# A change to a kernel

A Trainium2 kernel in raw Bass. Each change is traced through the code before it is run; then its result is given, and at the end why.

## The inputs

The reference program's inputs, by name, type and shape:

~~~text
x: float32 [64, 32, 128]
ctx_1024: float32 [64, 257, 128]
L0_xattn_wq: float32 [128, 1024]
L0_xattn_wk: float32 [128, 1024]
L0_xattn_wv: float32 [128, 1024]
L0_xattn_wo: float32 [1024, 128]
L0_xattn_bo: float32 [128]
L0_xattn_w1: float32 [128, 512]
L0_xattn_b1: float32 [512]
L0_xattn_w2: float32 [512, 128]
L0_xattn_b2: float32 [128]
L0_xattn_ln1_g: float32 [128]
L0_xattn_ln1_b: float32 [128]
L0_xattn_ln2_g: float32 [128]
L0_xattn_ln2_b: float32 [128]
L0_attn_Wq: float32 [8, 16, 128, 64]
L0_attn_bq: float32 [8, 16, 64]
L0_attn_Wk: float32 [8, 16, 128, 64]
L0_attn_bk: float32 [8, 16, 64]
L0_attn_Wv: float32 [8, 16, 128, 64]
L0_attn_bv: float32 [8, 16, 64]
L0_attn_Wo: float32 [8, 1024, 128]
L0_attn_bo: float32 [8, 128]
L0_attn_ln1_s: float32 [8, 128]
L0_attn_ln1_b: float32 [8, 128]
L0_attn_W1: float32 [8, 128, 512]
L0_attn_b1: float32 [8, 512]
L0_attn_W2: float32 [8, 512, 128]
L0_attn_b2: float32 [8, 128]
L0_attn_ln2_s: float32 [8, 128]
L0_attn_ln2_b: float32 [8, 128]
L0_ffn_w_gate: float32 [512, 128]
L0_ffn_w_up: float32 [512, 128]
L0_ffn_w_down: float32 [128, 512]
L1_xattn_Wq: float32 [128, 128]
L1_xattn_Wk: float32 [128, 128]
L1_xattn_Wv: float32 [128, 128]
L1_xattn_Wp: float32 [128, 128]
L1_xattn_focusing_factor: float32 []
L1_attn_Wq: float32 [128, 128]
L1_attn_Wk: float32 [128, 128]
L1_attn_Wv: float32 [128, 128]
L1_ffn_router_w: float32 [128, 8]
L1_ffn_gate_proj: float32 [8, 128, 352]
L1_ffn_up_proj: float32 [8, 128, 352]
L1_ffn_down_proj: float32 [8, 352, 128]
~~~

## The kernel

This version passes the check below. Parts that the changes do not touch are left out, as marked.

~~~python
from contextlib import ExitStack, contextmanager
import numpy as np
import concourse.bass as bass
from concourse import mybir
P = 128
B, S, D = 64, 32, 128
TOK = B * S
HALF = TOK // 2
BANK = 512
F32 = mybir.dt.float32
BF16 = mybir.dt.bfloat16
F32R = mybir.dt.float32r
ACT = mybir.ActivationFunctionType
ALU = mybir.AluOpType
AX_X = mybir.AxisListType.X
# ... lines 16 to 35 left out
def wait_past(eng, sem, value):
    if isinstance(value, int) and value <= 0:
        return
    eng.wait_ge(sem, value)
# ... lines 40 to 43 left out
class Chain:
    def __init__(self, eng, sem, base=0):
        self.eng, self.sem, self.base, self.n = eng, sem, base, 0
    def done(self, ins):
        ins.then_inc(self.sem, 1)
        self.n += 1
        self.eng.wait_ge(self.sem, self.base + self.n)
def bcast(ap, n):
    return ap.unsqueeze(2).broadcast_to([ap.shape[0], ap.shape[1], n])
def by_batch(ap):
    return ap.rearrange("p (b s) -> p b s", s=S)
def layernorm_all(nc, sems, ones, eps, src, dst, psum, tmp, loads=None):
    mean_ready, centred, squared, var_ready, rstd_ready, chain, done = sems
    parts = TOK // BANK
# ... lines 58 to 104 left out
def l0_attention(nc, x_in, consts, layers_dram):
    with ExitStack() as ctx:
        def sb(name, shape, dt=F32):
            return ctx.enter_context(nc.sbuf_tensor("a_" + name, shape, dt))
        sem = ctx.enter_context(semaphores(nc, "a_"))
        ones, eps5, eps6 = consts["mean"], consts["eps5"], consts["eps6"]
        tile_q, tile_k, tile_v, tile_t = (ctx.enter_context(nc.psum_tensor(f"a_ps{i}", [P, HALF], F32))
# ... lines 112 to 134 left out
        q_ready, k_ready, v_ready = sem("q_ready"), sem("k_ready"), sem("v_ready")
# ... lines 136 to 165 left out
        with nc.Block() as block:
# ... lines 167 to 174 left out
                def project(n, par, half, u, part):
                    tile, free, ready = ((tile_q, q_parts, q_ready), (tile_k, k_feat, k_ready),
                                         (tile_v, kv_prod, v_ready))[part]
                    wait_past(pe, free, n)
                    for j in range(2):
                        t0 = half * HALF + j * BANK
                        last = nc.tensor.matmul(bank(tile, j), col(par, part * HK + u * P, P),
                                                x[:, t0:t0 + BANK], start=True, stop=True)
                    last.then_inc(ready, 1)
# ... lines 184 to 333 left out
            def _(act):
# ... lines 335 to 366 left out
                def gelu_hidden(v, par):
                    wait_ahead(act, w2_done, v)
                    for c, tile in enumerate(UP_TILES):
                        act.wait_ge(hid_ready, 4 * v + c + 1)
                        nc.scalar.activation(hid[:, c, :], tile[:, :], ACT.Gelu_apprx_tanh,
                                             bias=bias(par, C_BF1 + c)).then_inc(hid_gelu, 1)
# ... lines 373 to 421 left out
                def tail_alone(v, par):
# ... lines 423 to 431 left out
                    def gelu_out_part(j):
                        wait_ahead(act, wo_done, v + 1 + j)
                        nc.scalar.activation(bank(g, j), bank(tile_t, j), ACT.Gelu_apprx_tanh,
                                             bias=bias(par, C_BO)).then_inc(gelu_done, 1)
                    def gelu_hidden_part(j):
                        for c in range(FCH):
                            act.wait_ge(hid_ready, 4 * v + 4 * j + c + 1)
                            nc.scalar.activation(bank(hid[:, c, :], j), bank(LAST_UP_TILES[c], j), ACT.Gelu_apprx_tanh,
                                                 bias=bias(par, C_BF1 + c)).then_inc(hid_gelu, 1)
                    def gelu_down_part(j):
                        wait_ahead(act, normed, 2 * v + 1 + j)
                        wait_ahead(act, w2_done, v + 1 + j)
                        nc.scalar.activation(bank(g, j), bank(tile_t, j), ACT.Gelu_apprx_tanh,
                                             bias=bias(par, C_BF2)).then_inc(gelu_done, 1)
# ... lines 446 to 468 left out
            def _(dve):
# ... lines 470 to 604 left out
                def tail_alone(v, par):
                    parts = [slice(j * BANK, (j + 1) * BANK) for j in range(2)]
# ... lines 607 to 643 left out
TILES = TOK // P
ROUND = 1.5 * 2.0 ** 23
def l0_ffn(nc, x_in, consts, dram):
    with ExitStack() as ctx:
        def sb(name, shape, dt=F32):
            return ctx.enter_context(nc.sbuf_tensor("f_" + name, shape, dt))
        sem = ctx.enter_context(semaphores(nc, "f_"))
        ones, ident, eps5 = consts["mean"], consts["ident"], consts["eps5"]
        banks = [ctx.enter_context(nc.psum_tensor(f"f_ps{i}", [P, HALF], F32)) for i in range(4)]
        xn = sb("xn", [P, TOK])
# ... lines 654 to 659 left out
        wt = sb("wt", [P, 3, FF], BF16)
# ... lines 661 to 669 left out
        scale = sb("scale", [P, TILES])
        back = sb("back", [P, TILES])
# ... lines 672 to 679 left out
        chain, wsum_done, wsum_read = sem("chain"), sem("wsum_done"), sem("wsum_read")
# ... lines 681 to 683 left out
        with nc.Block() as block:
            @block.tensor
            def _(pe):
# ... lines 687 to 692 left out
                turned = banks[3][:, :].bitcast(BF16).rearrange("p (t c) -> p t c", c=P)
# ... lines 694 to 697 left out
            def _(act):
                act.wait_ge(xq_turned, 1)
                turned = banks[3][:, :].bitcast(BF16).rearrange("p (t c) -> p t c", c=P)
# ... lines 701 to 738 left out
        with nc.Block() as block:
            @block.tensor
            def _(pe):
# ... lines 742 to 748 left out
                with pe.Fori(0, TILES // 2) as i:
                    for b in range(2):
                        pe.wait_ge(h_quant, 2 * i + (b + 1))
                        turned = banks[2][:, b * FF:(b + 1) * FF].bitcast(BF16)
# ... lines 753 to 767 left out
            def _(act):
                with act.Fori(0, TILES // 2) as i:
                    for b in range(2):
# ... lines 771 to 773 left out
                        nc.scalar.activation(gate[:, b, :], banks[b][:, 0:FF], ACT.Silu,
                                             scale=gback[:, bass.ds(t, 1)]).then_inc(gated, 1)
# ... lines 776 to 822 left out
def pack_ffn(a):
    down = a["L0_ffn_w_down"].T.reshape(FCH, P, D).transpose(1, 0, 2).reshape(P, 1, FF)
    return {"ffnw": np.ascontiguousarray(np.concatenate(
        [a["L0_ffn_w_gate"].T.reshape(P, 1, FF), a["L0_ffn_w_up"].T.reshape(P, 1, FF), down], axis=1))}
EXPERTS = 8
# ... lines 828 to 839 left out
def l1_moe(nc, x_in, consts, dram):
    with ExitStack() as ctx:
        def sb(name, shape, dt=F32):
            return ctx.enter_context(nc.sbuf_tensor("m_" + name, shape, dt))
        sem = ctx.enter_context(semaphores(nc, "m_"))
        ones, ident, eps5 = consts["mean"], consts["ident"], consts["eps5"]
        tile_g, tile_u, tile_o, tile_w = banks = [ctx.enter_context(nc.psum_tensor(f"m_ps{i}", [P, HALF], F32))
                                                  for i in range(4)]
        xn = sb("xn", [P, TOK])
# ... lines 849 to 861 left out
        beats = sb("beats", [P, TILES, EXPERTS])
        red = sb("red", [P, TILES])
        wt = sb("wt", [EXPERTS, TOK])
# ... lines 865 to 872 left out
        scores, chain, shifted, exped = (sem(n) for n in ("scores", "chain", "shifted", "exped"))
# ... lines 874 to 932 left out
        with nc.Block() as block:
# ... lines 934 to 941 left out
            def _(pe):
# ... lines 943 to 947 left out
                def spread(k, par, half):
# ... lines 949 to 976 left out
                def down(k, par, half):
# ... lines 978 to 1039 left out
            def _(dve):
# ... lines 1041 to 1059 left out
                def down(k, par, half):
# ... lines 1061 to 1071 left out
def pack_moe(a):
    down = np.zeros((EXPERTS, 3 * P, D), np.float32)
    down[:, :EF] = a["L1_ffn_down_proj"]
    down = down.reshape(EXPERTS, 3, P, D).transpose(0, 2, 1, 3).reshape(EXPERTS, P, 3 * D)
# ... lines 1076 to 1088 left out
def l1_attention(nc, x_in, consts, dram):
    with ExitStack() as ctx:
        def sb(name, shape, dt=F32):
            return ctx.enter_context(nc.sbuf_tensor("t_" + name, shape, dt))
        sem = ctx.enter_context(semaphores(nc, "t_"))
        ones, eps5 = consts["mean"], consts["eps5"]
        xn = sb("xn", [P, TOK])
# ... lines 1096 to 1099 left out
        with ExitStack() as inner:
            def sbi(name, shape, dt=F32):
                return inner.enter_context(nc.sbuf_tensor("t_" + name, shape, dt))
# ... lines 1103 to 1111 left out
            with ExitStack() as pctx:
                banks = [pctx.enter_context(nc.psum_tensor(f"t_ps{i}", [P, HALF], F32)) for i in range(4)]
# ... lines 1114 to 1116 left out
                projected, kept, stored, spread, cleared = (sem(n) for n in ("projected", "kept", "stored", "spread", "cleared"))
# ... lines 1118 to 1154 left out
            with ExitStack() as pctx:
# ... lines 1156 to 1167 left out
                def rows_of(ap):
                    return ap[:, :].rearrange("p (n j t) -> p n j t", j=HEADS, t=2)
# ... lines 1170 to 1173 left out
                with nc.Block() as block:
# ... lines 1175 to 1204 left out
                    def _(act):
                        def exponentials(i):
                            act.wait_ge(shifted, i + 1)
                            nc.scalar.activation(prob[:, :], prob[:, :], ACT.Exp).then_inc(exped, 1)
# ... lines 1209 to 1254 left out
        with ExitStack() as pctx:
            banks = [pctx.enter_context(nc.psum_tensor(f"t_pn{i}", [P, HALF], F32)) for i in range(4)]
            mu = sb("mu", [P, B])
            y_ready, y_mean, y_centred, y_squared, y_var = (sem(n) for n in ("y_ready", "y_mean", "y_centred", "y_squared", "y_var"))
            chain, var_sum, rstd_done, out_done = (sem(n) for n in ("chain", "var_sum", "rstd_done", "out_done"))
# ... lines 1260 to 1327 left out
LGROUPS = 4
KCH = 4
U_SLOTS = ((0, 1), (0, 2))
Y_SLOTS = ((0, 1), (2, 0), (1, 2))
def q_phase(nc, sem, x_in, consts, dram, w, w_loaded, vec, q_res, qn, wvo, wk_hi, wk_lo):
    with ExitStack() as inner:
        def sbi(name, shape, dt=F32):
            return inner.enter_context(nc.sbuf_tensor("x_" + name, shape, dt))
        ones, ident, eps5, back8 = consts["mean"], consts["ident"], consts["eps5"], consts["ln256"]
        banks = [inner.enter_context(nc.psum_tensor(f"x_pa{i}", [P, HALF], F32)) for i in range(4)]
# ... lines 1338 to 1343 left out
        qs = sbi("qs", [P, 2, HALF])
# ... lines 1345 to 1352 left out
        vl = sbi("vl", [P, 2 * LGROUPS, D])
# ... lines 1354 to 1360 left out
        for k, (src, dst) in enumerate(((x_in, q_res), (q_res, xq))):
# ... lines 1362 to 1372 left out
        with nc.Block() as block:
# ... lines 1374 to 1521 left out
            def _(dve):
# ... lines 1523 to 1529 left out
                def scale(t):
# ... lines 1531 to 1572 left out
                for g in range(LGROUPS):
                    wait_past(dve, zl_ready, g - 1)
                    for half in range(2):
                        dve.wait_ge(own_ready, 2 * g + (half + 1))
                        nc.vector.tensor_tensor(s_own[:, g % 2, half, :].rearrange("p (b s) -> p b s", s=S),
                                                own_ps[g % 2][:, half * BANK:(half + 1) * BANK].rearrange("p (b s) -> p b s", s=S),
                                                bcast(w[:, X_MASK:X_MASK + 16], S), ALU.mult).then_inc(own_done, 1)
# ... lines 1580 to 1582 left out
def context_loop(nc, sem, consts, dram, w, vec, q_res, qn, wvo, wk_hi, wk_lo):
    with ExitStack() as inner:
        def sbi(name, shape, dt=F32):
            return inner.enter_context(nc.sbuf_tensor("x_" + name, shape, dt))
        def bank_of(name):
            return inner.enter_context(nc.psum_tensor("x_b_" + name, [P, BANK], F32))
# ... lines 1589 to 1627 left out
        with nc.Block() as block:
# ... lines 1629 to 1636 left out
            def _(pool):
                gb = w[:, X_G:X_G + D].unsqueeze(1).broadcast_to([P, CT, D])
                bb = w[:, X_B:X_B + D].unsqueeze(1).broadcast_to([P, CT, D])
                for j in range(pairs):
                    pool.wait_ge(x_done, j + 1)
                    for e in range(2):
                        b = 2 * j + e
                        wait_past(pool, y_ready, b - 5)
# ... lines 1645 to 1648 left out
            def _(pe):
                def turn(b):
# ... lines 1651 to 1654 left out
                    last.then_inc(turned, 1)
                def keys(b, c):
# ... lines 1657 to 1662 left out
                    last.then_inc(k_ready, 1)
# ... lines 1664 to 1670 left out
                def outputs(b, i):
# ... lines 1672 to 1674 left out
                    if i == CT - 1:
                        ins.then_inc(y_ready, 1)
# ... lines 1677 to 1725 left out
            def _(act):
                nc.scalar.preload_act_table_set(LOG_EXP)
                def inverse_std(j):
                    act.wait_ge(mv_done, j + 1)
                    nc.scalar.activation(rstd[:, :], mv[:, :, 1], ACT.Ln, bias=eps5).then_inc(rv_log, 1)
                    act.wait_ge(rv_log, j + 1)
                    nc.scalar.activation(rstd[:, :], rstd[:, :], ACT.Exp, scale=-0.5).then_inc(r_done, 1)
                def turn(b):
                    act.wait_ge(turned, b + 1)
                    wait_past(act, a_ready, CT * (b - 3))
                    nc.scalar.activation(kt_hi[:, b % 4, :], b_turn[:, 0:CT * P], ACT.Copy).then_inc(kt_high, 1)
                def square(b, c):
                    n = KCH * b + c
                    act.wait_ge(k_ready, n + 1)
                    wait_past(act, n_summed, n - 1)
                    nc.scalar.activation(sqk[:, n % 2, :], b_k[n % 2][:, :], ACT.Square).then_inc(k_squared, 1)
                def inverse_norm(b):
                    act.wait_ge(n_kept, b + 1)
                    nc.scalar.activation(rn[:, b % 4, :], rn[:, b % 4, :], ACT.Ln, scale=NORM_SCALE).then_inc(n_log, 1)
                    act.wait_ge(n_log, b + 1)
                    nc.scalar.activation(rn[:, b % 4, :], rn[:, b % 4, :], ACT.Exp, scale=-0.5, bias=back8).then_inc(rn_done, 1)
                def high(n):
                    G, r = n // 4, n % 4
                    wait_past(act, a_ready, CT * (GB * (G - 1) + 4))
                    for par in range(2):
                        act.wait_ge(u_ready, 2 * n + 2)
                        nc.scalar.activation(u_hi[:, u_quarters(G), 4 * r + par:4 * r + 4:2, :].rearrange("p q h t -> p h q t"),
                                             b_u[par][:, :].rearrange("p (h q t) -> p h q t", h=2, q=2), ACT.Copy).then_inc(u_high, 1)
                def keep(b):
                    act.wait_ge(y_ready, b + 1)
                    wait_past(act, z_ready, b // GB - 1 + b % GB // 4)
                    nc.scalar.activation(yg[:, y_slot(b), :, q_tok(b)], b_y[:, :].rearrange("p (h s) -> p h s", s=S),
                                         ACT.Copy).then_inc(y_kept, 1)
# ... lines 1759 to 1784 left out
            def _(dve):
# ... lines 1786 to 1805 left out
                def norm(b, c):
                    n = KCH * b + c
                    dve.wait_ge(k_squared, n + 1)
                    nc.vector.tensor_reduce(rn[:, b % 4, 8 * c:8 * c + 8], sqk[:, n % 2, :].rearrange("p (h d) -> p h d", d=XDH),
                                            AX_X, ALU.add).then_inc(n_summed, 1)
# ... lines 1811 to 1813 left out
                def weigh(b, i):
                    dve.wait_ge(rn_done, b + 1)
                    wait_past(dve, y_ready, b)
                    dve.wait_ge(a_ready, CT * b + i + 1)
                    nc.vector.tensor_tensor(sc[:, i, :].rearrange("p (h s) -> p h s", s=S), b_a[i][:, :].rearrange("p (h s) -> p h s", s=S),
                                            bcast(rn[:, b % 4, XH * i:XH * (i + 1)], S), ALU.mult).then_inc(sc_done, 1)
# ... lines 1820 to 1826 left out
                def add_z(G):
                    dve.wait_ge(z_ready, G + 1)
                    first, second = Y_SLOTS[G % 3]
# ... lines 1830 to 1865 left out
def l0_xattn(nc, x_in, consts, dram):
    with ExitStack() as ctx:
        def sb(name, shape, dt=F32):
            return ctx.enter_context(nc.sbuf_tensor("x_" + name, shape, dt))
        sem = ctx.enter_context(semaphores(nc, "x_"))
        ones, ident, eps5, back8 = consts["mean"], consts["ident"], consts["eps5"], consts["ln256"]
# ... lines 1872 to 1876 left out
        with ExitStack() as attn:
            def sba(name, shape, dt=F32):
                return attn.enter_context(nc.sbuf_tensor("x_" + name, shape, dt))
# ... lines 1880 to 1884 left out
        with ExitStack() as inner:
# ... lines 1886 to 1893 left out
            with ExitStack() as norm:
                banks = [norm.enter_context(nc.psum_tensor(f"x_pm{i}", [P, HALF], F32)) for i in range(4)]
                layernorm_all(nc, ln_sems, ones, eps5, q_res, xm, banks, tmp, loads=load_mlp)
# ... lines 1897 to 1900 left out
            parts = TOK // BANK
            def of(t):
                return slice(t * BANK, (t + 1) * BANK)
            with nc.Block() as block:
                @block.tensor
                def _(pe):
                    def up(t, c):
# ... lines 1908 to 1912 left out
                    def down(t, c):
# ... lines 1914 to 1920 left out
                    for t in range(parts + 1):
                        for c in range(4):
                            if t < parts:
                                up(t, c)
                            if t:
                                down(t - 1, c)
                @block.scalar
                def _(act):
                    for n in range(4 * parts):
                        act.wait_ge(h_ready, n + 1)
                        wait_past(act, o_ready, n // 4 - 1)
                        nc.scalar.activation(hid[:, n // 4 % 2, n % 4, :], h_ps[n % 4][:, :], ACT.Gelu, bias=vec(1 + n % 4)).then_inc(h_gelu, 1)
                @block.vector
                def _(dve):
                    for t in range(parts):
                        nc.vector.tensor_scalar(xm[:, of(t)], xm[:, of(t)], vec(8), vec(9), ALU.mult, ALU.add).then_inc(xm_ready, 1)
                    nc.vector.tensor_tensor(x_in[:, :], x_in[:, :], q_res[:, :], ALU.add).then_inc(x_added, 1)
                    dve.wait_ge(x_added, 1)
                    for t in range(parts):
                        dve.wait_ge(o_ready, t + 1)
                        nc.vector.scalar_tensor_tensor(out=x_in[:, of(t)], in0=o_ps[t % 2][:, :], scalar=vec(5), in1=x_in[:, of(t)],
                                                       op0=ALU.add, op1=ALU.add).then_inc(o_added, 1)
def pack_xattn0(a):
    n = lambda k: a["L0_xattn_" + k]
    rows = lambda m: m.reshape(-1, P, D).transpose(1, 0, 2).reshape(P, -1)
    along = lambda v: np.broadcast_to(v.reshape(1, D), (P, D))
    col = lambda v: v.reshape(-1, P).T
    own = np.tile(np.eye(16, dtype=np.float32), (P // 16, 1))
    packed = np.concatenate([n("wq"), rows(n("wv").T), rows(n("wo")), n("wk"), rows(n("wk").T),
                             along(n("ln1_g")), along(n("ln1_b")), col(n("bo")), col(n("b1")),
                             col(n("b2")), col(n("ln1_g")), col(n("ln1_b")), col(n("ln2_g")), col(n("ln2_b")),
                             own, n("w1"), rows(n("w2"))], axis=1)
    assert packed.shape[1] == X_FIRST + XCOLS
    return {"xattn_w": np.ascontiguousarray(packed), "ctx": a["ctx_1024"]}
XH1 = 16
XDH1 = D // XH1
KEEP = 5
CTX_UNITS = B // 4
UT = 8
FIRST = 3
KV = D + 1
Y_WQ, Y_WK, Y_WV, Y_WP, Y_M32, Y_M257, Y_F, Y_LAST = 0, 128, 256, 384, 512, 640, 768, 769
YCOLS = Y_LAST + B
def l1_xattn(nc, x_in, consts, dram):
    with ExitStack() as ctx:
        def sb(name, shape, dt=F32):
            return ctx.enter_context(nc.sbuf_tensor("y_" + name, shape, dt))
        sem = ctx.enter_context(semaphores(nc, "y_"))
        ones, ident, eps5, eps6 = consts["mean"], consts["ident"], consts["eps5"], consts["eps6"]
        k_tile0, k_tile1, v_tile, kv = banks = [ctx.enter_context(nc.psum_tensor(f"y_ps{i}", [P, HALF], F32)) for i in range(4)]
        k_tile = (k_tile0, k_tile1)
        xn = sb("xn", [P, TOK])
        qt = sb("qt", [P, TOK])
        w = sb("w", [P, YCOLS])
        cx = sb("cx", [P, 2, UT * P])
# ... lines 1976 to 2003 stand in the diff
            sp.dma_start(w[:, :], dram["xattn1_w"]).then_inc(w_loaded, 16)
            for par in range(2):
                sp.dma_start(cx[:, par, :], dram["ctx_t"][par]).then_inc(c_loaded[par], 16)
        ln_sems = [sem(n) for n in ("ln_mean", "ln_centred", "ln_squared", "ln_var", "ln_rstd", "ln_chain", "ln_normed")]
        layernorm_all(nc, ln_sems, ones, eps5, x_in, xn, banks, ex[:, :, :].rearrange("p a b -> p (a b)"), first_loads)
        factor = w[:, Y_F:Y_F + 1]
        LAST = FIRST + CTX_UNITS - 1
        def rows_of(n):
            return B if isinstance(n, int) and n == 2 else P
        def tiles_of(n):
            return 1 if isinstance(n, int) and n == 2 else UT
        def all_steps(eng, step):
            for n in range(FIRST + 1):
                step(n, n % 2, 0)
            with eng.Fori(0, (CTX_UNITS - 4) // 2) as i:
                for par in range(2):
                    step(2 * i + (FIRST + 1 + par), (FIRST + 1 + par) % 2, i)
            for n in range(LAST - 2, LAST + 1):
                step(n, n % 2, 0)
        with nc.Block() as block:
            @block.sync
            def _(sp):
                with sp.Fori(0, (CTX_UNITS - 2) // 2) as i:
                    for par in range(2):
                        sp.wait_ge(v_ready, 2 * i + (par + 2))
                        sp.dma_start(cx[:, par, :], dram["ctx_t"][bass.ds(2 * i + (par + 2), 1)].rearrange("a p c -> (a p) c")
# ... lines 2030 to 2084 stand in the diff
                        pe.wait_ge(scaled, n + 1)
                        wait_past(pe, qt_done, n)
                        for t in range(UT):
                            last = nc.tensor.transpose(kv[:, t * P:(t + 1) * P], ex[:, b, t * P:(t + 1) * P], ident)
                        last.then_inc(turned, 1)
                    if not fixed or n >= FIRST:
                        if fixed and n == FIRST:
                            pe.wait_ge(qt_done, 2)
                            pe.wait_ge(spread, 1)
                        sums(n, b)
                all_steps(pe, step)
                outputs(LAST)
                pe.wait_ge(y_done, CTX_UNITS)
                for h in range(2):
                    for j in range(2):
                        t0 = h * HALF + j * BANK
                        last = nc.tensor.matmul(k_tile[h][:, j * BANK:(j + 1) * BANK], w[:, Y_WP:Y_WP + P], xn[:, t0:t0 + BANK],
                                                start=True, stop=True)
                    last.then_inc(o_ready, 1)
            @block.scalar
            def _(act):
                nc.scalar.preload_act_table_set(LOG_EXP)
                def negative(m, b):
                    r, c = rows_of(m), tiles_of(m) * P
                    act.wait_ge(k_ready, m + 1)
# ... lines 2110 to 2123 stand in the diff
                    nc.scalar.activation(lg[0:r, b, 0:c * P], ab[0:r, b, 0:c * P], ACT.Ln).then_inc(log_done, 1)
                    act.wait_ge(log_done, m + 1)
                    nc.scalar.activation(lg[0:r, b, 0:c * P], lg[0:r, b, 0:c * P], ACT.Copy, scale=factor[0:r]).then_inc(zf_done, 1)
                def exponentials(m, b):
                    r = rows_of(m)
                    act.wait_ge(nm_done, m + 1)
                    if not isinstance(m, int) or m > FIRST + 1:
                        act.wait_ge(kv_ready, m - (FIRST + 1))
                    elif m >= 2:
                        act.wait_ge(turned, min(m - 1, 2))
                    dst = el[:, :] if r == B else ex[:, b, :]
                    for t in range(tiles_of(m)):
                        last = nc.scalar.activation(dst[:, t * P:(t + 1) * P], lg[0:r, b, t * P:(t + 1) * P], ACT.Exp,
                                                    bias=nm[0:r, b, t:t + 1], accum_out=esum[0:r, b, t:t + 1])
                    last.then_inc(exp_done, 1)
                act.wait_ge(w_loaded, 16)
                negative(0, 0)
                negative(1, 1)
                logs(0, 0)
                exponentials(0, 0)
                def step(n, b, i):
# ... lines 2145 to 2164 stand in the diff
            def _(dve):
                def absolute(m, b):
                    r, c = rows_of(m), tiles_of(m)
                    dve.wait_ge(neg_done, m + 1)
                    wait_past(dve, log_done, m - 1)
                    nc.vector.scalar_tensor_tensor(out=ab[0:r, b, 0:c * P], in0=k_tile[b][0:r, 0:c * P], scalar=1e-6,
                                                   in1=lg[0:r, b, 0:c * P], op0=ALU.add, op1=ALU.max).then_inc(abs_done, 1)
                    dve.wait_ge(abs_done, m + 1)
                    tiles = ab[0:r, b, 0:c * P].rearrange("p (t d) -> p t d", d=P)
                    nc.vector.tensor_reduce(total[0:r, b, 0:c], tiles, AX_X, ALU.add).then_inc(red_done, 1)
# ... lines 2175 to 2262 stand in the diff
                mask_sums(LAST)
                divide(LAST)
                for h in range(2):
                    t = slice(h * HALF, (h + 1) * HALF)
# ... lines 2267 to 2274 stand in the diff
    assert packed.shape[1] == YCOLS
    units = ctx[:, :CTX - 1].transpose(0, 2, 1).reshape(CTX_UNITS, 4, D, CTX - 1).transpose(0, 2, 1, 3).reshape(CTX_UNITS, D, -1)
    return {"xattn1_w": np.ascontiguousarray(packed), "ctx_t": np.ascontiguousarray(units)}
CONST_COLS = 384
def host_consts():
    c = np.zeros((P, CONST_COLS), np.float32)
    c[:, 0:128] = 1.0 / D
    c[:, 128:256] = np.eye(P, dtype=np.float32)
    c[:, 256] = 1e-5
    c[:, 257] = 1e-6
    c[:, 258] = 8.0 * np.log(2.0)
    return c
def consts_of(c):
    return {"mean": c[:, 0:128], "ident": c[:, 128:256], "eps5": c[:, 256:257], "eps6": c[:, 257:258],
            "ln256": c[:, 258:259]}
def pack_layers(a):
    qkv = [a["L0_attn_" + n].transpose(0, 2, 1, 3).reshape(LAYERS, D, HK) for n in ("Wq", "Wk", "Wv")]
    wo = a["L0_attn_Wo"].reshape(LAYERS, CH, P, D).transpose(0, 2, 1, 3).reshape(LAYERS, P, CH * D)
    w2 = a["L0_attn_W2"].reshape(LAYERS, FCH, P, D).transpose(0, 2, 1, 3).reshape(LAYERS, P, FCH * D)
    bq = [a["L0_attn_" + n].reshape(LAYERS, CH, P).transpose(0, 2, 1) for n in ("bq", "bk", "bv")]
    v = lambda n: a["L0_attn_" + n].reshape(LAYERS, P, 1)
    b1 = a["L0_attn_b1"].reshape(LAYERS, FCH, P).transpose(0, 2, 1)
    return np.ascontiguousarray(np.concatenate(
        qkv + [wo, a["L0_attn_W1"], w2] + bq + [v("bo"), v("ln1_s"), v("ln1_b"), b1, v("b2"), v("ln2_s"), v("ln2_b")], axis=2))
def perceiver(nc, x_in, const_dram, out, xattn0, layers, ffn, xattn1, attn1, moe):
    with ExitStack() as ctx:
        x = ctx.enter_context(nc.sbuf_tensor("x_all", [P, TOK], F32))
        c = ctx.enter_context(nc.sbuf_tensor("consts", [P, CONST_COLS], F32))
        x_loaded, x_stored = (ctx.enter_context(nc.semaphore(n)) for n in ("x_loaded", "x_stored"))
        with nc.Block() as block:
            @block.sync
            def _(sp):
                sp.dma_start(x[:, :], x_in).then_inc(x_loaded, 16)
                sp.dma_start(c[:, :], const_dram).then_inc(x_loaded, 16)
# ... lines 2309 to 2321 left out
def kernel(**inputs):
    import concourse.bacc as bacc
    from concourse.bass_utils import run_bass_kernel_spmd
    a = {k: np.asarray(v) for k, v in inputs.items()}
    nc = bacc.Bacc("TRN2", target_bir_lowering=False, num_devices=1)
    arrays = {}
    def dram(name, array):
        arrays[name] = np.ascontiguousarray(array)
        return nc.dram_tensor(name, arrays[name].shape, mybir.dt.from_np(arrays[name].dtype), kind="ExternalInput").ap()
# ... lines 2331 to 2340 left out
~~~

## The check

Each version is built for the chip and then run in the instruction-level simulator with its race detector on. The run must end, and the outputs must be finite and agree with the reference within bounds. A version can fail by a data race, a semaphore race, a deadlock, NaN or inf, wrong values, a read of memory that it has not written, or a refusal by the build. The simulator fills memory that was never written with NaN and refuses most reads of bytes that still belong to an earlier tile.

## Change 1, to the kernel above

~~~diff
--- before.py
+++ after.py
@@ -1976,28 +1976,27 @@
         lg = sb("lg", [P, 2, UT * P])
         ab = sb("ab", [P, 2, UT * P])
         ex = sb("ex", [P, 2, UT * P])
-        beats = sb("beats", [P, 3, UT * XH1, XDH1], BF16)
-        ahead = sb("ahead", [P, UT * XH1, XDH1], BF16)
-        behind = sb("behind", [P, UT * XH1, XDH1], BF16)
-        later = sb("later", [P, 1, XDH1], BF16)
+        beats = sb("beats", [P, 3, UT, P], BF16)
+        ahead = sb("ahead", [P, UT, P], BF16)
+        behind = sb("behind", [P, UT, P], BF16)
+        later = sb("later", [P, 1, P], BF16)
         total = sb("total", [P, 2, UT])
-        zmax = sb("zmax", [P, UT])
         nm = sb("nm", [P, 2, UT])
         esum = sb("esum", [P, 2, UT])
-        scale = sb("scale", [P, UT])
+        scale = sb("scale", [P, 2, UT])
         vs = sb("vs", [P, 2, UT, KV])
         el = sb("el", [B, P])
         vl = sb("vl", [B, KV])
         vlm = sb("vlm", [B, B, KV])
         kvm = sb("kvm", [P, 4, P])
-        zm = sb("zm", [P, 4, P])
+        qk = sb("qk", [P, 4, S])
         zr = sb("zr", [P, 4 * S])
         names = ("w_loaded", "c_loaded0", "c_loaded1", "k_ready", "v_ready", "neg_done", "abs_done", "red_done", "log_done",
-                 "zf_done", "nm_done", "exp_done", "v_kept", "zmax_done", "chain", "s_chain", "z_chain", "sel_done", "scaled", "turned", "qt_done",
+                 "zf_done", "nm_done", "exp_done", "v_kept", "chain", "s_chain", "z_log", "z_inv", "sel_done", "scale_set", "scaled", "turned", "qt_done",
                  "kv_ready", "kvm_done", "y_ready", "y_done", "spread", "ranks_set", "o_ready", "o_added")
         s = {n: sem(n) for n in names}
         (w_loaded, c_loaded0, c_loaded1, k_ready, v_ready, neg_done, abs_done, red_done, log_done, zf_done, nm_done, exp_done,
-         v_kept, zmax_done, chain, s_chain, z_chain, sel_done, scaled, turned, qt_done, kv_ready, kvm_done, y_ready, y_done, spread, ranks_set,
+         v_kept, chain, s_chain, z_log, z_inv, sel_done, scale_set, scaled, turned, qt_done, kv_ready, kvm_done, y_ready, y_done, spread, ranks_set,
          o_ready, o_added) = (s[n] for n in names)
         c_loaded = (c_loaded0, c_loaded1)
         def first_loads(sp):
@@ -2030,55 +2029,64 @@
                                      ).then_inc(c_loaded[par], 16)
             @block.tensor
             def _(pe):
-                def project(m, b, i):
+                def tokens_of(m, t, b):
+                    if isinstance(m, int) and m < 2:
+                        t0 = (m * UT + t) * P
+                        return xn[:, t0:t0 + P]
+                    if isinstance(m, int) and m == 2:
+                        return w[:, Y_LAST:Y_LAST + B]
+                    return cx[:, 1 - b, t * P:(t + 1) * P]
+                def project_k(m, b, i):
                     wait_past(pe, abs_done, m - 1)
-                    if isinstance(m, int) and m < 2:
-                        for t in range(UT):
-                            t0 = (m * UT + t) * P
-                            last = nc.tensor.matmul(k_tile[b][:, t * P:(t + 1) * P], xn[:, t0:t0 + P], w[:, Y_WQ:Y_WQ + P],
-                                                    start=True, stop=True)
-                        last.then_inc(k_ready, 1)
-                        return
-                    left = isinstance(m, int) and m == 2
-                    if not left:
-                        j0 = (1 - b)
+                    if not isinstance(m, int) or m > 2:
+                        j0 = 1 - b
                         if isinstance(m, int):
                             pe.wait_ge(c_loaded[j0], 16 * ((m - FIRST) // 2 + 1))
                         else:
                             pe.wait_ge(c_loaded[j0], 16 * i + (32 if j0 else 48))
+                    c0 = Y_WQ if isinstance(m, int) and m < 2 else Y_WK
+                    for t in range(tiles_of(m)):
+                        last = nc.tensor.matmul(k_tile[b][0:rows_of(m), t * P:(t + 1) * P], tokens_of(m, t, b), w[:, c0:c0 + P],
+                                                start=True, stop=True)
+                    last.then_inc(k_ready, 1)
+                def project_v(m, b):
                     wait_past(pe, v_kept, m - 2)
-                    for tile, c0, ready in ((k_tile[b], Y_WK, k_ready), (v_tile, Y_WV, v_ready)):
-                        for t in range(tiles_of(m)):
-                            tokens = w[:, Y_LAST:Y_LAST + B] if left else cx[:, 1 - b, t * P:(t + 1) * P]
-                            last = nc.tensor.matmul(tile[0:rows_of(m), t * P:(t + 1) * P], tokens, w[:, c0:c0 + P],
-                                                    start=True, stop=True)
-                        last.then_inc(ready, 1)
+                    for t in range(tiles_of(m)):
+                        last = nc.tensor.matmul(v_tile[0:rows_of(m), t * P:(t + 1) * P], tokens_of(m, t, b), w[:, Y_WV:Y_WV + P],
+                                                start=True, stop=True)
+                    last.then_inc(v_ready, 1)
                 def sums(n, b):
-                    pe.wait_ge(scaled, n + 1)
+                    pe.wait_ge(scale_set, n + 1)
+                    pe.wait_ge(v_kept, n - 1)
                     pe.wait_ge(sel_done, n + 1)
-                    wait_past(pe, y_done, n - FIRST)
+                    wait_past(pe, kvm_done, n - FIRST)
+                    for h in range(2):
+                        nc.tensor.matmul(kv[:, h * BANK:h * BANK + 2 * KV], el[:, :],
+                                         vlm[:, bass.ds(n * 4 + (2 * h - 4 * FIRST), 2), :].rearrange("p q c -> p (q c)"),
+                                         start=True, stop=False)
                     for q in range(4):
                         out = kv[:, q // 2 * BANK + q % 2 * KV:q // 2 * BANK + (q % 2 + 1) * KV]
                         for t in range(2):
-                            nc.tensor.matmul(out, ex[:, b, (2 * q + t) * P:(2 * q + t + 1) * P], vs[:, b, 2 * q + t, :],
-                                             start=(t == 0), stop=False)
-                        last = nc.tensor.matmul(out, el[:, :], vlm[:, n * 4 + (q - 4 * FIRST), :], start=False, stop=True)
+                            last = nc.tensor.matmul(out, ex[:, b, (2 * q + t) * P:(2 * q + t + 1) * P], vs[:, b, 2 * q + t, :],
+                                                    start=False, stop=(t == 1 and q % 2 == 1))
                     last.then_inc(kv_ready, 1)
                 def outputs(n):
                     pe.wait_ge(kvm_done, n - (FIRST - 1))
+                    wait_past(pe, y_done, n - FIRST)
                     for q in range(4):
                         qs = qt[:, bass.ds(n * (4 * S) + (q * S - FIRST * 4 * S), S)]
                         nc.tensor.matmul(kv[:, 384 + q * S:384 + (q + 1) * S], kvm[:, q, :], qs, start=True, stop=True)
-                        last = nc.tensor.matmul(kv[:, BANK + 384 + q * S:BANK + 384 + (q + 1) * S], zm[:, q, :], qs,
-                                                start=True, stop=True)
-                    last.then_inc(y_ready, 1)
+                    nc.tensor.matmul(kv[:, BANK + 384:BANK + 512], w[:, Y_M257:Y_M257 + P], qk[:, :, :].rearrange("p q s -> p (q s)"),
+                                     start=True, stop=True).then_inc(y_ready, 1)
                 pe.wait_ge(w_loaded, 16)
-                project(0, 0, 0)
-                project(1, 1, 0)
+                project_k(0, 0, 0)
+                project_k(1, 1, 0)
                 def step(n, b, i):
                     fixed = isinstance(n, int)
                     if not fixed or n + 2 <= LAST:
-                        project(n + 2, b, i)
+                        project_k(n + 2, b, i)
+                    if not fixed or 2 <= n + 1 <= LAST:
+                        project_v(n + 1, 1 - b)
                     if not fixed or n > FIRST:
                         outputs(n - 1)
                     if fixed and n < 2:
@@ -2110,14 +2118,21 @@
                     wait_past(act, exp_done, m - 1)
                     nc.scalar.activation(lg[0:r, b, 0:c], k_tile[b][0:r, 0:c], ACT.Identity, scale=-0.01, bias=eps6[0:r]).then_inc(neg_done, 1)
                 def keep_values(m, b):
-                    if isinstance(m, int) and m < 2:
-                        return
                     act.wait_ge(v_ready, m - 1)
+                    act.wait_ge(scale_set, m + 1)
                     if isinstance(m, int) and m == 2:
-                        nc.scalar.activation(vl[:, 0:D], v_tile[0:B, 0:D], ACT.Copy).then_inc(v_kept, 1)
+                        nc.scalar.activation(vl[:, 0:D], v_tile[0:B, 0:D], ACT.Copy, scale=scale[0:B, b, 0:1]).then_inc(v_kept, 1)
                         return
                     wait_past(act, kv_ready, m - (FIRST + 1))
-                    nc.scalar.activation(vs[:, b, :, 0:D], v_tile[:, :].rearrange("p (t d) -> p t d", d=D), ACT.Copy).then_inc(v_kept, 1)
+                    for t in range(UT):
+                        last = nc.scalar.activation(vs[:, b, t, 0:D], v_tile[:, t * P:(t + 1) * P], ACT.Copy, scale=scale[:, b, t:t + 1])
+                    last.then_inc(v_kept, 1)
+                def invert_z(n):
+                    act.wait_ge(y_ready, n - (FIRST - 1))
+                    wait_past(act, y_done, n - FIRST)
+                    nc.scalar.activation(zr[:, :], kv[:, BANK + 384:BANK + 512], ACT.Ln, bias=eps6).then_inc(z_log, 1)
+                    act.wait_ge(z_log, n - (FIRST - 1))
+                    nc.scalar.activation(zr[:, :], zr[:, :], ACT.Exp, scale=-1.0).then_inc(z_inv, 1)
                 def logs(m, b):
                     r, c = rows_of(m), tiles_of(m)
                     act.wait_ge(abs_done, m + 1)
@@ -2145,20 +2160,24 @@
                     fixed = isinstance(n, int)
                     if not fixed or n < LAST:
                         logs(n + 1, 1 - b)
+                    if not fixed or n >= 2:
+                        keep_values(n, b)
+                    if not fixed or n < LAST:
+                        exponentials(n + 1, 1 - b)
                     if not fixed or n + 2 <= LAST:
                         negative(n + 2, b)
-                    if not fixed or n < LAST:
-                        exponentials(n + 1, 1 - b)
+                    if not fixed or n > FIRST:
+                        invert_z(n - 1)
                     if fixed and n < 2:
                         act.wait_ge(turned, n + 1)
                         nc.scalar.activation(qt[:, n * HALF:(n + 1) * HALF], kv[:, :], ACT.Copy).then_inc(qt_done, 1)
-                    if not fixed or n + 2 <= LAST:
-                        keep_values(n + 2, b)
                 all_steps(act, step)
+                invert_z(LAST)
             LINKS = 3 * (XDH1 - 1)
             @block.gpsimd
             def _(pool):
-                pool.wait_ge(scaled, 3)
+                pool.wait_ge(scale_set, 3)
+                pool.wait_ge(v_kept, 1)
                 nc.gpsimd.tensor_tensor(vlm[:, :, :], vl[:, :].unsqueeze(1).broadcast_to([B, B, KV]),
                                         bcast(ident[0:B, 0:B], KV), ALU.mult).then_inc(spread, 1)
             @block.vector
@@ -2175,88 +2194,93 @@
                 def minus_max(m, b):
                     r, c = rows_of(m), tiles_of(m)
                     dve.wait_ge(zf_done, m + 1)
-                    nc.vector.tensor_reduce(zmax[0:r, 0:c], lg[0:r, b, 0:c * P].rearrange("p (t d) -> p t d", d=P), AX_X,
-                                            ALU.max).then_inc(zmax_done, 1)
-                    dve.wait_ge(zmax_done, m + 1)
                     wait_past(dve, exp_done, m - 1)
-                    nc.vector.tensor_scalar(nm[0:r, b, 0:c], zmax[0:r, 0:c], -1.0, None, ALU.mult).then_inc(nm_done, 1)
+                    nc.vector.tensor_reduce(nm[0:r, b, 0:c], lg[0:r, b, 0:c * P].rearrange("p (t d) -> p t d", d=P), AX_X,
+                                            ALU.max, negate=True).then_inc(nm_done, 1)
                 def scales(n, b):
                     r, c = rows_of(n), tiles_of(n)
+                    dve.wait_ge(exp_done, n + 1)
+                    wait_past(dve, v_kept, n - 3)
                     k = Chain(dve, s_chain, 2 * n)
-                    k.done(nc.vector.reciprocal(scale[0:r, 0:c], esum[0:r, b, 0:c]))
-                    k.done(nc.vector.scalar_tensor_tensor(out=scale[0:r, 0:c], in0=total[0:r, b, 0:c], scalar=1.0 / D,
-                                                          in1=scale[0:r, 0:c], op0=ALU.mult, op1=ALU.mult))
-                def choose(n, b):
-                    r, g = rows_of(n), tiles_of(n) * XH1
-                    dve.wait_ge(exp_done, n + 1)
-                    v = (ex[:, b, :] if r == P else el[:, :]).rearrange("p (g i) -> p g i", i=XDH1)
-                    up, down = ahead[0:r, 0:g, :], behind[0:r, 0:g, :]
-                    width, count = XDH1, [LINKS * n]
+                    of = scale[0:r, b, 0:c]
+                    k.done(nc.vector.reciprocal(of, esum[0:r, b, 0:c]))
+                    k.done(nc.vector.scalar_tensor_tensor(out=of, in0=total[0:r, b, 0:c], scalar=1.0 / D,
+                                                          in1=of, op0=ALU.mult, op1=ALU.mult))
+                    if isinstance(n, int) and n < 2:
+                        return
+                    if isinstance(n, int) and n == 2:
+                        nc.vector.tensor_copy(vl[:, D:KV], scale[0:B, b, 0:1]).then_inc(scale_set, 3)
+                        return
+                    wait_past(dve, kv_ready, n - (FIRST + 1))
+                    nc.vector.tensor_copy(vs[:, b, :, D:KV], scale[:, b, :].unsqueeze(2)).then_inc(scale_set, 1)
+                def choose(n, b, between):
+                    r, c = rows_of(n), tiles_of(n)
+                    v = (ex[:, b, :] if r == P else el[:, :]).rearrange("p (t d) -> p t d", d=P)
+                    up, down = ahead[0:r, 0:c, :], behind[0:r, 0:c, :]
+                    count = [LINKS * n]
+                    def first(d):
+                        return slice(0, P - d * XH1)
+                    def from_(d):
+                        return slice(d * XH1, P)
                     def step(ins, back):
                         ins.then_inc(chain, 1)
                         count[0] = count[0] + 1
                         dve.wait_ge(chain, count[0] - back)
                     def compare(d, out, back):
-                        step(nc.vector.tensor_tensor(out, v[:, :, 0:width - d], v[:, :, d:width], ALU.is_ge), back)
-                    won = [beats[0:r, k, 0:g, :] for k in range(3)]
-                    compare(1, down[:, :, 0:width - 1], 0)
-                    compare(2, won[2][:, :, 0:width - 2], 1)
-                    step(nc.vector.tensor_tensor(up[:, :, 1:width], down[:, :, 0:width - 1],
-                                                 later[0:r, :, 1:width].broadcast_to([r, g, width - 1]), ALU.add), 1)
-                    for d in range(2, width):
+                        step(nc.vector.tensor_tensor(out, v[:, :, first(d)], v[:, :, from_(d)], ALU.is_ge), back)
+                    won = [beats[0:r, k, 0:c, :] for k in range(3)]
+                    compare(1, down[:, :, first(1)], 0)
+                    compare(2, won[2][:, :, first(2)], 1)
+                    step(nc.vector.tensor_tensor(up[:, :, from_(1)], down[:, :, first(1)],
+                                                 later[0:r, :, from_(1)].broadcast_to([r, c, P - XH1]), ALU.add), 1)
+                    for d in range(2, XDH1):
                         k = d % 3
-                        if d + 1 < width:
-                            compare(d + 1, won[(d + 1) % 3][:, :, 0:width - d - 1], 1)
-                        step(nc.vector.tensor_tensor(down[:, :, 0:width - d], down[:, :, 0:width - d], won[k][:, :, 0:width - d], ALU.add), 1)
-                        step(nc.vector.tensor_tensor(up[:, :, d:width], up[:, :, d:width], won[k][:, :, 0:width - d], ALU.add),
-                             1 if d + 1 < width else 0)
+                        if d + 1 < XDH1:
+                            compare(d + 1, won[(d + 1) % 3][:, :, first(d + 1)], 1)
+                        step(nc.vector.tensor_tensor(down[:, :, first(d)], down[:, :, first(d)], won[k][:, :, first(d)], ALU.add), 1)
+                        step(nc.vector.tensor_tensor(up[:, :, from_(d)], up[:, :, from_(d)], won[k][:, :, first(d)], ALU.add),
+                             1 if d + 1 < XDH1 else 0)
+                        if d == 3:
+                            between()
                     step(nc.vector.tensor_tensor(won[0], up, down, ALU.subtract), 0)
                     nc.vector.scalar_tensor_tensor(out=v, in0=won[0], scalar=float(KEEP), in1=v, op0=ALU.is_lt, op1=ALU.mult).then_inc(sel_done, 1)
                 def mask_sums(n):
                     dve.wait_ge(kv_ready, n - (FIRST - 1))
+                    wait_past(dve, y_ready, n - FIRST)
                     parts = kv[:, :].rearrange("p (h c) -> p h c", h=2)[:, :, 0:2 * KV].rearrange("p h (e c) -> p h e c", c=KV)
-                    for dst, src, c0 in ((kvm, parts[:, :, :, 0:D], Y_M32), (zm, parts[:, :, :, D:KV].broadcast_to([P, 2, 2, D]), Y_M257)):
-                        mask = w[:, c0:c0 + D].unsqueeze(1).unsqueeze(1).broadcast_to([P, 2, 2, D])
-                        last = nc.vector.tensor_tensor(dst[:, :, :].rearrange("p (h e) c -> p h e c", e=2), src, mask, ALU.mult)
-                    last.then_inc(kvm_done, 1)
+                    mask = w[:, Y_M32:Y_M32 + D].unsqueeze(1).unsqueeze(1).broadcast_to([P, 2, 2, D])
+                    nc.vector.tensor_tensor(kvm[:, :, :].rearrange("p (h e) c -> p h e c", e=2), parts[:, :, :, 0:D], mask, ALU.mult)
+                    qs = qt[:, bass.ds(n * (4 * S) - FIRST * 4 * S, 4 * S)].rearrange("p (h e s) -> p h e s", h=2, e=2)
+                    nc.vector.tensor_tensor(qk[:, :, :].rearrange("p (h e) s -> p h e s", e=2), parts[:, :, :, D:KV].broadcast_to([P, 2, 2, S]),
+                                            qs, ALU.mult).then_inc(kvm_done, 1)
                 def divide(n):
-                    dve.wait_ge(y_ready, n - (FIRST - 1))
-                    k = Chain(dve, z_chain, 2 * n - 2 * FIRST)
-                    k.done(nc.vector.tensor_scalar(zr[:, :], kv[:, BANK + 384:BANK + 512], 1e-6, None, ALU.add))
-                    k.done(nc.vector.reciprocal(zr[:, :], zr[:, :]))
+                    dve.wait_ge(z_inv, n - (FIRST - 1))
                     nc.vector.tensor_tensor(xn[:, bass.ds(n * (4 * S) - FIRST * 4 * S, 4 * S)], kv[:, 384:512], zr[:, :],
                                             ALU.mult).then_inc(y_done, 1)
                 dve.wait_ge(w_loaded, 16)
                 absolute(0, 0)
                 minus_max(0, 0)
                 for buffer, i in ((ahead, 0), (behind, XDH1 - 1)):
-                    nc.vector.memset(buffer[:, :, i:i + 1], float(XDH1 - 1 - i))
+                    nc.vector.memset(buffer[:, :, i * XH1:(i + 1) * XH1], float(XDH1 - 1 - i))
                 for i in range(XDH1):
-                    last = nc.vector.memset(later[:, :, i:i + 1], float(XDH1 - 1 - i))
+                    last = nc.vector.memset(later[:, :, i * XH1:(i + 1) * XH1], float(XDH1 - 1 - i))
                 last.then_inc(ranks_set, 1)
                 dve.wait_ge(ranks_set, 1)
                 def step(n, b, i):
                     fixed = isinstance(n, int)
+                    def between():
+                        if not fixed or n > FIRST:
+                            mask_sums(n - 1)
+                        if not fixed or n < LAST:
+                            minus_max(n + 1, 1 - b)
                     if not fixed or n < LAST:
                         absolute(n + 1, 1 - b)
-                    choose(n, b)
-                    if not fixed or n > FIRST:
-                        mask_sums(n - 1)
-                    if not fixed or n < LAST:
-                        minus_max(n + 1, 1 - b)
                     scales(n, b)
+                    choose(n, b, between)
                     if fixed and n < 2:
                         dve.wait_ge(sel_done, n + 1)
                         nc.vector.tensor_tensor(ex[:, b, :].rearrange("p (t d) -> p t d", d=P), ex[:, b, :].rearrange("p (t d) -> p t d", d=P),
-                                                bcast(scale[:, :], P), ALU.mult).then_inc(scaled, 1)
-                    elif fixed and n == 2:
-                        dve.wait_ge(v_kept, 1)
-                        nc.vector.tensor_copy(vl[:, D:KV], scale[0:B, 0:1])
-                        nc.vector.tensor_scalar(vl[:, 0:D], vl[:, 0:D], scale[0:B, 0:1], None, ALU.mult).then_inc(scaled, 1)
-                    else:
-                        dve.wait_ge(v_kept, n - 1)
-                        nc.vector.tensor_copy(vs[:, b, :, D:KV], scale[:, :].unsqueeze(2))
-                        nc.vector.tensor_tensor(vs[:, b, :, 0:D], vs[:, b, :, 0:D], bcast(scale[:, :], D), ALU.mult).then_inc(scaled, 1)
+                                                bcast(scale[:, b, :], P), ALU.mult).then_inc(scaled, 1)
                     if not fixed or n > FIRST:
                         divide(n - 1)
                 all_steps(dve, step)
@@ -2267,8 +2291,10 @@
                     dve.wait_ge(o_ready, h + 1)
                     nc.vector.tensor_tensor(x_in[:, t], x_in[:, t], k_tile[h][:, :], ALU.add).then_inc(o_added, 1)
 def pack_xattn1(a):
+    by_place = np.arange(D).reshape(XH1, XDH1).T.reshape(-1)
     wt = [a["L1_xattn_" + n].T for n in ("Wq", "Wk", "Wv", "Wp")]
-    same_head = np.kron(np.eye(XH1, dtype=np.float32), np.ones((XDH1, XDH1), np.float32))
+    wt[0:2] = [m[:, by_place] for m in wt[0:2]]
+    same_head = np.kron(np.eye(XH1, dtype=np.float32), np.ones((XDH1, XDH1), np.float32))[by_place]
     factor = np.broadcast_to(a["L1_xattn_focusing_factor"].reshape(1, 1), (P, 1))
     ctx = a["ctx_1024"]
     packed = np.concatenate(wt + [same_head / S, same_head / CTX, factor, ctx[:, CTX - 1].T], axis=1).astype(np.float32)
~~~

### Trace

1. Hunks in order.
- Buffers: `beats/ahead/behind/later` reshaped; `zmax`, `zm` go; `scale` becomes [P,2,UT]; new `qk`; semaphores `z_log`, `z_inv`, `scale_set` added.
- PE: `project` splits into `project_k`, `project_v`; `sums` gets new waits and start flags on `kv`; `outputs` uses `qk`; `project_v(n+1)` moves a step later.
- ACT: `keep_values` scales by `scale`; new `invert_z` reads `kv` bank 1; step reordered.
- Pool: waits `scale_set>=3`, `v_kept>=1`.
- DVE: `minus_max`, `scales`, `choose`, `mask_sums`, `divide`, memsets, step order.
- Packing: `by_place` permutes Wq, Wk columns and `same_head` rows.

2. Constants: XDH1=8, FIRST=3, LAST=18, KV=129. Steps 0..4 and 16..18 are fixed, the loop runs n=5+2i+par for i<6. Counts: `scale_set` is 3 after n=2, then n+1. `project_v(m)` runs m=2..18, so `v_ready` and `v_kept` reach m-1. `kv_ready`, `kvm_done`, `y_ready`, `z_inv`, `y_done` reach n-2 after unit n. `scaled` reaches 2, used only at n<2. `chain` per `choose`: 3, plus five compares, twelve adds, one subtract: 21 = LINKS.

3. Deadlock? Step n:
PE: project_k(n+2), project_v(n+1), outputs(n-1), sums(n).
ACT: logs(n+1), keep_values(n), exponentials(n+1), negative(n+2), invert_z(n-1).
DVE: absolute(n+1), scales(n), choose(n) holding mask_sums(n-1) and minus_max(n+1), divide(n-1).
project_k(n+2) needs `abs_done>=n+1`, absolute(n), from DVE step n-1. project_v(n+1) needs `v_kept>=n-1`, keep(n), which needs scales(n), project_v(n) and `kv_ready>=n-4+... m-(FIRST+1)`, sums(n-2); all earlier. outputs(n-1) needs mask_sums(n-1), which needs sums(n-1) and outputs(n-2), PE step n-1. exponentials(n+1) needs minus_max(n+1), after logs(n+1). absolute(n+2) needs negative(n+2), ACT step n, ahead of invert_z. divide(n-1) needs invert_z(n-1), needing project_k(n+2) and outputs(n-1). sums(n) needs choose(n). No cycle. At n=3, `spread` needs keep(2), ACT step 2, and `qt_done>=2` comes in ACT step 1. The sync wait `v_ready >= 2i+par+2` is project_v(2i+par+3), the last reader of unit 2i+par in `cx`; project_k of the unit it loads comes in the next PE step. It still ends.

4. Loop waits with register values: `v_kept, n-3` is 2 at n=5; `y_ready, n-3` in mask_sums(4) is 1. All positive. `pe.wait_ge(v_kept, n-1)` at n=3 is 2.

5. `kv` banks. Does invert_z(n-1), reading bank 1, overlap sums(n), writing both banks? sums(n) no longer waits `y_done`; it waits `kvm_done >= n-3`, which is mask_sums(n-1). Its other waits: `scale_set>=n+1`, `v_kept>=n-1` (keep(n), ACT step n, before invert_z(n-1)), `sel_done>=n+1` (choose(n), before divide(n-1) in DVE order). At n=4: outputs(3) raises `y_ready` to 1, PE goes straight into sums(4) once `sel_done>=5`. DVE then runs divide(3), which waits `z_inv>=1` and reads `kv[:, 384:512]`, bank 0. ACT's invert_z(3) reads `kv[:, 896:1024]`, bank 1. PE's sums(4) writes columns 0..257 and 512..769 with no wait on `z_inv` or `y_done`. The bytes are disjoint, the banks and quadrants are the same. The Trainium skill, PSUM — Partial Sum Buffer, states that a TensorE write and a ScalarE or VectorE access on one bank × quadrant collide even at disjoint columns. The old line `wait_past(pe, y_done, n - FIRST)` in `sums` closed this; it has moved to `outputs`, where outputs(n) follows sums(n). divide(n-1) and sums(n) both start from the end of choose(n), so this is an unordered bank conflict on every unit from n=4.

6. Further bank pairs. mask_sums(n) on DVE reads both banks; invert_z(n-1) precedes it through divide(n-1), same DVE queue after `z_inv`. invert_z(n) follows outputs(n), which follows `kvm_done`. divide reads bank 0 after `z_inv`. outputs(n) waits divide(n-1). These close; only sums is exposed.

7. Accumulation flags in `sums`. Each bank gets one `start=True` matmul over 258 columns, all 128 partitions, setting those bits; the eight `start=False` matmuls add. outputs' `start=True` clears the banks before the next sums, which restarts. `start` clears bits, not data, so the columns 384.. survive for divide. Values are right. `vlm` index: n=18, h=1 gives 72+2-12=62, two rows, inside 64.

8. `kvm`, `qk`. The first `tensor_tensor` in mask_sums carries no increment; the second on the same FIFO engine does, as in the removed loop. Overwrite waits `y_ready>=n-3`, outputs(n-1). `qt` reaches DVE ordered through `kv_ready`, behind PE's `qt_done>=2`. One PSUM input each. Algebra: z[j,s] = Σ_i mask[i,j]·ksum[i]·q[i,s], equal to the old `zm` product. `Ln` with `bias=eps6` then `Exp(-x)` gives the reciprocal; the argument is non-negative plus 1e-6.

9. `scale`. scales(n) waits `exp_done>=n+1` and `v_kept>=n-3`, keep(n-2), the last reader of that parity. At n=2,3 the earlier readers are DVE's own multiplies. `total[b]` was written in absolute(n), a full `choose` earlier. keep waits `scale_set>=m+1`. `vs[...,D]` overwrite waits `kv_ready>=n-4`, which is sums(n-2). `v_tile`: project_v(m) waits keep(m-1). `esum[b]`: exponentials(n+2) follows `nm_done` from minus_max(n+2), later than scales(n). `zr`: invert_z(n) waits `y_done>=n-3`. All ordered.

10. `ex[b]`: exponentials(m) waits `kv_ready>=m-4`, sums(m-2). `lg[b]`: negative(n+2) waits `exp_done>=n+1`. `k_tile[b]`: `abs_done` wait retained. choose loses its `exp_done` wait, which scales(n) now takes before it.

11. Ranking layout. New column i*16+h holds head h, place i; `first(d)`/`from_(d)` shift by d*16. Memsets: `ahead` place 0 = 7, `behind` place 7 = 0, `later` all places; every read region is written. `between()` sits between chain steps without touching `chain` or those buffers. `same_head[by_place]` has permuted rows for key features and plain columns for values, which suits both masks.

12. `negate=True` on `tensor_reduce`: the Trainium skill does not say whether it is accepted; nothing printed refuses it. SBUF shrinks slightly with `zm` replaced by `qk`.

13. Weighing. Counts, values and SBUF ordering hold. The fault is step 5: PE writes into `kv` banks 0 and 1 in sums(n) with nothing ordering them against ACT's and DVE's reads of the same banks, first at n=4. The columns are disjoint, so a byte-level check alone would miss it, but it is a bank conflict on every schedule. The forecast is a race reported on the PSUM banks of `kv`.

Verdict before the run: it fails with a data race (chance of passing: 33 in 100).

### Result

The version failed with a data race.

~~~text
PsumBankConflict: PSUM bank conflict (core 0): PE WRITE(y_ps3) and the earlier DVE READ(y_ps3) both use PSUM bank 6, partitions 0-31, and nothing orders them: the earlier instruction is DVE instruction #2420 and engine PE is only synchronized with DVE instructions through #2419.
Prior Instruction I-14027 : DVE TensorTensor out=[dt.float32@y_xn_set:R[DVE_tmp_14028][[2048, 128], [1, 128]]] in=[dt.float32@y_ps3_set+384:[[1024, 128], [1, 128]], dt.float32@y_zr_set:[[128, 128], [1, 128]]] op=AluOpType.mult  update:S[y_y_done]++1
Current Instruction I-13151 :  PE Matmult out=[dt.float32@y_ps3_set:[[1024, 128], [1, 258]]] in=[dt.float32@y_vlm_set:R[PE_tmp_13149][[8256, 64], [1, 258]], dt.float32@y_el_set:[[128, 64], [1, 128]]] start_tensor_calc=True stop_tensor_calc=False tile_size=(64, 128) tile_position=(0, 0) 
~~~

## Trying a fix

Step 5 found this: PE #13151 is the `vlm` matmul of `sums`, DVE #14027 the multiply of `divide`, and bank 6 is the first bank of `kv` (`y_ps3`). `sums(n)` must wait for `divide(n-1)`, whose `z_inv` wait also covers ACT's read of bank 7.

~~~diff
--- before.py
+++ after.py
@@ -2060,5 +2060,5 @@
                     pe.wait_ge(v_kept, n - 1)
                     pe.wait_ge(sel_done, n + 1)
-                    wait_past(pe, kvm_done, n - FIRST)
+                    wait_past(pe, y_done, n - FIRST)
                     for h in range(2):
                         nc.tensor.matmul(kv[:, h * BANK:h * BANK + 2 * KV], el[:, :],
~~~

`y_done >= n - 3` is reached by `divide(n-1)`, behind `mask_sums(n-1)` in DVE order and behind `invert_z(n-1)` through `z_inv`, so it covers every read of `kv` and the replaced wait. No cycle arises: `divide(n-1)` needs `outputs(n-1)`, issued before `sums(n)`. The risk is a hidden fault, such as the register-held `kv_ready >= 0` waits at n = 4, or values outside the bounds; neither looks probable. Chance of passing: 88 in 100.

The patched version passed the check.

With the wait for `y_done` back in `sums`, the check reports neither this conflict nor any other; the patched version was not run on a chip. The patch cures the fault. It gives up the overlap of `sums(n)` with `divide(n-1)` and `invert_z(n-1)`; the rest of the change stays. The cause's "PE #13151" and "DVE #14027" are I-13151 and I-14027 in the message, where # counts DVE instructions. No hunk was tested alone.

## Why change 1 failed

The rule is the one that step 5 takes from the Trainium skill, PSUM — Partial Sum Buffer: accesses of two engines to one bank × quadrant must be ordered, even at disjoint columns. Before the change, `wait_past(pe, y_done, n - FIRST)` in `sums` supplied that order. On a chip an overlap raises `PSUM_COLLISION` and can corrupt the read into `xn` (not run).

The trace in hindsight. Step 5 decided it, with the right pair and cause.

Step 2 is false in "Steps 0..4 and 16..18 are fixed, the loop runs n=5+2i+par". `range(FIRST + 1)` gives 0..3, and the loop runs n=4+2i+par, 4..15.

Step 4's "All positive" is therefore false. At n=4 several register waits are 0: `y_ready` in `mask_sums(3)`, `y_done` in `outputs(3)` and `invert_z(3)`, and `kv_ready` in `scales(4)` and `keep_values(4)`. Each is met at once, and the check accepted them in the patched version.

Step 9's "a full `choose` earlier" fails for n=0, where `absolute(0, 0)` precedes every `choose`.

Step 12's doubt about `negate=True` is settled: the build accepted it.

Step 13's "on every schedule" is too strong for a chip. The accesses are unordered on every schedule, but they collide only where they overlap in time.

To carry over. When a wait before a matmul into PSUM is moved or switched to another semaphore, list every earlier ScalarE and VectorE access to the same bank × quadrant, disjoint columns included. Check that the waits that remain before the matmul, taken together, order it after each of them.
